# First version of a software-pipelined two-layer graph kernel: factored Gram attention, adjacency mixing and two layer norms, with hand-placed semaphores on five engines

A Trainium2 kernel in raw Bass, reviewed for correctness before it was run.

## The reference

~~~python
import numpy as np
import jax
import jax.numpy as jnp
def _softmax(x, axis=-1):
    return jax.nn.softmax(x, axis=axis)
def _gelu(x):
    return jax.nn.gelu(x, approximate=True)
def _silu(x):
    return jax.nn.silu(x)
def _sigmoid(x):
    return jax.nn.sigmoid(x)
def _layernorm(x, axis=-1, eps=1e-05):
    m = jnp.mean(x, axis=axis, keepdims=True)
    v = jnp.var(x, axis=axis, keepdims=True)
    return (x - m) / jnp.sqrt(v + eps)
def _scatter_add(tgt, idx, src, axis=0):
    return tgt.at[idx].add(src)
def _segment_sum(src, seg, n):
    return jax.ops.segment_sum(src, seg, n)
kernel_name = 'mk_adj_resnorm_d2_adj_r2_c2de1d'
def setup_inputs(seed: int=0):
    np.random.seed(seed)
    _w = jnp.asarray
    def _rec_inputs():
        import jax
        import jax.numpy as jnp
        _gk = jax.random.key(seed)
        x = 7.22e-05 + 1 * jax.random.normal(jax.random.fold_in(_gk, 1), (128, 64, 512), jnp.float32)
        _a = jax.random.bernoulli(jax.random.fold_in(_gk, 2), 0.0625, (64, 64))
        _a = jnp.logical_or(_a, jnp.swapaxes(_a, -1, -2))
        _a = jnp.logical_or(_a, jnp.eye(64, dtype=bool))
        _af = _a.astype(jnp.float32)
        adj = _af
        return (x, adj)
    x, adj = _rec_inputs()
    def _L0_gnn_setup():
        import jax, jax.numpy as jnp
        import numpy as np
        EPS = 1e-08
        def _row_stochastic_causal(A, causal_mask):
            A = A * causal_mask
            deg = jnp.maximum(A.sum(axis=-1, keepdims=True), EPS)
            return A / deg
        key = jax.random.key(seed)
        k = jax.random.split(key, 5)
        B, N, D = (4, 1024, 512)
        s = 1.0 / np.sqrt(D)
        h = jax.random.normal(k[0], (B, N, D), dtype=jnp.float32)
        W_lang = jax.random.normal(k[1], (D, D), dtype=jnp.float32) * s
        W_grav = jax.random.normal(k[2], (D, D), dtype=jnp.float32) * s
        W_V = jax.random.normal(k[3], (D, D), dtype=jnp.float32) * s
        W_O = jax.random.normal(k[4], (D, D), dtype=jnp.float32) * s
        causal_mask = jnp.tril(jnp.ones((N, N), dtype=jnp.float32))
        gate_logit = jnp.zeros((), jnp.float32)
        log_sigma = jnp.zeros((), jnp.float32)
        return {'h': h, 'causal_mask': causal_mask, 'W_lang': W_lang, 'W_grav': W_grav, 'W_V': W_V, 'W_O': W_O, 'gate_logit': gate_logit, 'log_sigma': log_sigma}
    _L0_gnn_all = _L0_gnn_setup()
    _L0_gnn_in = {k: v for k, v in _L0_gnn_all.items() if k in ('W_lang', 'W_grav', 'W_V', 'W_O', 'gate_logit', 'log_sigma')}
    del _L0_gnn_all
    def _L1_gnn_setup():
        import jax, jax.numpy as jnp
        import numpy as np
        DIM = 199
        K_HOP = 3
        def _khop_support(n, k):
            A = np.eye(n, dtype=np.float64)
            idx = np.arange(n)
            A[idx, (idx + 1) % n] = 1.0
            A[(idx + 1) % n, idx] = 1.0
            S = np.linalg.matrix_power(A, k)
            return (S > 0).astype(np.float32)
        key = jax.random.key(seed)
        kx, kk = jax.random.split(key)
        batch, n, f = (128, DIM, 512)
        x = jax.random.normal(kx, (batch, n, f), dtype=jnp.float32)
        support = jnp.asarray(_khop_support(n, K_HOP))
        limit = float(np.sqrt(6.0 / (n + n)))
        kernel = jax.random.uniform(kk, (n, n), minval=-limit, maxval=limit, dtype=jnp.float32)
        bias = jnp.zeros((f,), dtype=jnp.float32)
        return {'x': x, 'support': support, 'kernel': kernel, 'bias': bias}
    _L1_gnn_all = _L1_gnn_setup()
    _L1_gnn_in = {k: v for k, v in _L1_gnn_all.items() if k in ('bias',)}
    del _L1_gnn_all
    return {'x': x, 'adj': adj, 'L0_gnn_W_lang': _L0_gnn_in['W_lang'], 'L0_gnn_W_grav': _L0_gnn_in['W_grav'], 'L0_gnn_W_V': _L0_gnn_in['W_V'], 'L0_gnn_W_O': _L0_gnn_in['W_O'], 'L0_gnn_gate_logit': _L0_gnn_in['gate_logit'], 'L0_gnn_log_sigma': _L0_gnn_in['log_sigma'], 'L1_gnn_bias': _L1_gnn_in['bias']}
def reference(x, adj, L0_gnn_W_lang, L0_gnn_W_grav, L0_gnn_W_V, L0_gnn_W_O, L0_gnn_gate_logit, L0_gnn_log_sigma, L1_gnn_bias):
    import jax
    import jax.numpy as jnp
    def _L0_gnn_ref(h, causal_mask, W_lang, W_grav, W_V, W_O, gate_logit, log_sigma):
        import jax, jax.numpy as jnp
        import numpy as np
        EPS = 1e-08
        def _row_stochastic_causal(A, causal_mask):
            A = A * causal_mask
            deg = jnp.maximum(A.sum(axis=-1, keepdims=True), EPS)
            return A / deg
        z_l = jnp.einsum('bnd,ed->bne', h, W_lang)
        z_g = jnp.einsum('bnd,ed->bne', h, W_grav)
        v = jnp.einsum('bnd,ed->bne', h, W_V)
        N = h.shape[-2]
        not_eye = 1.0 - jnp.eye(N, dtype=h.dtype)
        zn = z_l / jnp.maximum(jnp.linalg.norm(z_l, axis=-1, keepdims=True), EPS)
        A_l = jnp.maximum(jnp.einsum('bnd,bmd->bnm', zn, zn), 0.0) * not_eye
        sq = jnp.sum(z_g * z_g, axis=-1, keepdims=True)
        d2 = jnp.maximum(sq + jnp.swapaxes(sq, -1, -2) - 2.0 * jnp.einsum('bnd,bmd->bnm', z_g, z_g), 0.0)
        sigma = jnp.exp(log_sigma)
        A_g = jnp.exp(-d2 / (2.0 * sigma * sigma)) * not_eye
        K_l = _row_stochastic_causal(A_l, causal_mask)
        K_g = _row_stochastic_causal(A_g, causal_mask)
        w_l = jax.nn.sigmoid(gate_logit)
        K = w_l * K_l + (1.0 - w_l) * K_g
        out = jnp.einsum('bnm,bmd->bnd', K, v)
        return jnp.einsum('bnd,ed->bne', out, W_O)
    def _L1_gnn_ref(x, support, kernel, bias):
        import jax, jax.numpy as jnp
        import numpy as np
        DIM = 199
        K_HOP = 3
        def _khop_support(n, k):
            A = np.eye(n, dtype=np.float64)
            idx = np.arange(n)
            A[idx, (idx + 1) % n] = 1.0
            A[(idx + 1) % n, idx] = 1.0
            S = np.linalg.matrix_power(A, k)
            return (S > 0).astype(np.float32)
        W = support * kernel
        out = jnp.einsum('bnf,nm->bmf', x, W)
        out = out + bias
        return out
    x = _layernorm(x + _L0_gnn_ref(x, adj, L0_gnn_W_lang, L0_gnn_W_grav, L0_gnn_W_V, L0_gnn_W_O, L0_gnn_gate_logit, L0_gnn_log_sigma), axis=-1)
    x = _layernorm(x + _L1_gnn_ref(x, adj, adj, L1_gnn_bias), axis=-1)
    return x
_drawn_inputs = setup_inputs
def setup_inputs(seed=0):
    import zlib
    import numpy as np
    out = dict(_drawn_inputs(seed))
    spreads = {'L1_gnn_bias': (0.0, 0.1)}
    factors = {}
    for name, (base, spread) in spreads.items():
        noise = np.random.default_rng([zlib.crc32(name.encode()), seed]).standard_normal(out[name].shape)
        drawn = base * np.exp(spread * noise) if base else spread * noise
        out[name] = jnp.asarray(drawn.astype(out[name].dtype))
    for name, factor in factors.items():
        out[name] = (out[name] * factor).astype(out[name].dtype)
    return out
~~~

## The kernel

A first version; none has passed the check yet.

The kernel runs both graph layers and both layer norms over 16 blocks of 512 tokens. PE, ACT, DVE, Pool and SP each run their own stream, and block s is projected while s-1 is in attention and s-2 is in mixing. The two score matrices come from W^T W, stored as a half-diagonal upper block triangle, so that a Gram block is P plus its transpose; W_V and W_O are folded into one matrix. Most products run as three fp32r passes over a high and a low part to stay close to fp32. The block-diagonal adjacency with the identity added does the second layer and its residual in one matmul.

~~~python
from contextlib import ExitStack
import concourse.bass as bass
from concourse import mybir
GRAPHS, NODES, DIM = 128, 64, 512
PART = 128
TOKENS = GRAPHS * NODES
BLOCK = 512
NB = TOKENS // BLOCK
TPB = BLOCK // PART
DC = DIM // PART
TRI = DC * (DC + 1) // 2
FILLS = 2 * DC + TPB
RING = 4
EPS = 1e-8
LN_EPS = 1e-5
(SUM_A, SUM_B, DIAG, SQ, SQ_MAX, GRAV_ROWS, DIAG_R, COS_ROWS, DIST, COS, A_LANG, A_GRAV, DEG,
 DEG_MAX, DEG_INV, FACTOR, SCALED, K_A, K_B) = range(1, 20)
ATTN_STEPS = 19
def tri(i, j):
    return (i * DC - i * (i - 1) // 2 + (j - i)) * PART
def build(nc, x, xT, adj, w_lang, w_grav, w_v, w_oT, gate, log_sigma, bias, consts, out):
    fp32, fp32r = mybir.dt.float32, mybir.dt.float32r
    ALU, ACT, AX = mybir.AluOpType, mybir.ActivationFunctionType, mybir.AxisListType
    x_blk = x.rearrange("(s t p) d -> s p t d", t=TPB, p=PART)
    out_blk = out.rearrange("(s t p) d -> s p t d", t=TPB, p=PART)
    with ExitStack() as ctx:
        def sb(name, shape, dt=fp32):
            return ctx.enter_context(nc.sbuf_tensor(name, shape, dt))
        def sem(name):
            return ctx.enter_context(nc.semaphore(name))
        h = sb("h", [PART, TPB, DIM])
        hT = sb("hT", [PART, DC, BLOCK])
        hT_hi = [sb(f"hT_hi{p}", [PART, DC, BLOCK], fp32r) for p in range(2)]
        hT_lo = [sb(f"hT_lo{p}", [PART, DC, BLOCK], fp32r) for p in range(2)]
        UT_hi = sb("UT_hi", [PART, DC, 2, BLOCK], fp32r)
        UT_lo = sb("UT_lo", [PART, DC, 2, BLOCK], fp32r)
        y_hi = [sb(f"y_hi{p}", [PART, TPB, DIM], fp32r) for p in range(2)]
        y_lo = [sb(f"y_lo{p}", [PART, TPB, DIM], fp32r) for p in range(2)]
        U_hi = [sb(f"U_hi{w}", [PART, TRI * PART], fp32r) for w in range(2)]
        U_lo = [sb(f"U_lo{w}", [PART, TRI * PART], fp32r) for w in range(2)]
        MT_hi = sb("MT_hi", [PART, DC, DIM], fp32r)
        MT_lo = sb("MT_lo", [PART, DC, DIM], fp32r)
        PT = sb("PT", [PART, TPB, 2, PART])
        S = sb("S", [PART, 2, TPB, NODES])
        D = sb("D", [PART, 2, TPB, NODES])
        K = sb("K", [PART, TPB, PART])
        KT_hi = sb("KT_hi", [PART, TPB, PART], fp32r)
        KT_lo = sb("KT_lo", [PART, TPB, PART], fp32r)
        r = sb("r", [PART, TPB, DIM])
        h1_hi = sb("h1_hi", [PART, TPB, DIM], fp32r)
        h1_lo = sb("h1_lo", [PART, TPB, DIM], fp32r)
        o = sb("o", [PART, TPB, DIM])
        W1 = sb("W1", [PART, PART])
        W1_hi = sb("W1_hi", [PART, PART], fp32r)
        W1_lo = sb("W1_lo", [PART, PART], fp32r)
        cst = sb("cst", [PART, 2 * PART + NODES])
        ident = cst[:, 0:PART]
        same = cst[:, PART:2 * PART]
        eye = cst[:, 2 * PART:2 * PART + NODES]
        adj2 = sb("adj2", [PART, NODES])
        mask = sb("mask", [PART, NODES])
        bias_b = sb("bias_b", [PART, DIM])
        scal = sb("scal", [PART, 2])
        gain = sb("gain", [PART, 2, TPB])
        wtmp = sb("wtmp", [PART, 4])
        neg_c = sb("neg_c", [PART, 1])
        sq = sb("sq", [PART, 2, TPB])
        rq = sb("rq", [PART, TPB])
        rn = sb("rn", [PART, TPB])
        deg = sb("deg", [PART, 2, TPB])
        minus_half = sb("minus_half", [PART, TPB])
        minus_one = sb("minus_one", [PART, TPB])
        ln_eps = sb("ln_eps", [PART, TPB])
        st = [sb(f"st{n}", [PART, TPB, 6]) for n in range(2)]
        mv = [sb(f"mv{n}", [PART, TPB, 2]) for n in range(2)]
        var_e = [sb(f"var_e{n}", [PART, TPB]) for n in range(2)]
        rstd = [sb(f"rstd{n}", [PART, TPB]) for n in range(2)]
        neg_m = [sb(f"neg_m{n}", [PART, TPB]) for n in range(2)]
        shift = [sb(f"shift{n}", [PART, TPB]) for n in range(2)]
        ring = [ctx.enter_context(nc.psum_tensor(f"ring{b}", [PART, BLOCK], fp32))
                for b in range(RING)]
        lowp = ctx.enter_context(nc.psum_tensor("lowp", [PART, TPB, 2, PART], fp32))
        highp = ctx.enter_context(nc.psum_tensor("highp", [PART, TPB, 2, PART], fp32))
        low2 = lowp[:, :, :, :].rearrange("p (b t) w n -> p b (t w n)", b=2)
        high2 = highp[:, :, :, :].rearrange("p (b t) w n -> p b (t w n)", b=2)
        bcast = high2[:, 0, :].rearrange("p (w t n) -> p w t n", w=2, t=TPB)
        KTp = high2[:, 1, :].rearrange("p (t n) -> p t n", t=TPB)
        w_loaded = [sem(f"w_loaded{n}") for n in range(4)]
        small_loaded = sem("small_loaded")
        hT_loaded = sem("hT_loaded")
        h_loaded = sem("h_loaded")
        out_stored = sem("out_stored")
        w_hi_ready = sem("w_hi_ready")
        w_lo_ready = sem("w_lo_ready")
        act_setup = sem("act_setup")
        dve_setup = sem("dve_setup")
        pool_setup = sem("pool_setup")
        hT_hi_ready = sem("hT_hi_ready")
        hT_lo_ready = sem("hT_lo_ready")
        proj_filled = sem("proj_filled")
        proj_hi = sem("proj_hi")
        proj_lo = sem("proj_lo")
        gram_filled = sem("gram_filled")
        gram_taken = sem("gram_taken")
        pt_filled = sem("pt_filled")
        attn_step = sem("attn_step")
        rnorm_ready = sem("rnorm_ready")
        bcast_filled = sem("bcast_filled")
        exp_ready = sem("exp_ready")
        kt_filled = sem("kt_filled")
        kt_hi_ready = sem("kt_hi_ready")
        kt_lo_ready = sem("kt_lo_ready")
        ky_filled = sem("ky_filled")
        ky_taken = sem("ky_taken")
        stat = [sem(f"stat{n}") for n in range(2)]
        ln_step = [sem(f"ln_step{n}") for n in range(2)]
        h1_ready = sem("h1_ready")
        h1_lo_ready = sem("h1_lo_ready")
        mix_filled = sem("mix_filled")
        mix_taken = sem("mix_taken")
        out_ready = sem("out_ready")
        SMALL_LOADS = 6
        def ge(eng, semaphore, value):
            if not isinstance(value, int) or value > 0:
                eng.wait_ge(semaphore, value)
        def live(s, back):
            return not isinstance(s, int) or 0 <= s - back < NB
        def pipeline(eng, iteration):
            iteration(0, 0)
            iteration(1, 1)
            with eng.Fori(1, NB // 2 - 1) as i:
                iteration(2 * i, 0)
                iteration(2 * i + 1, 1)
            for s in range(NB - 2, NB + 2):
                iteration(s, s % 2)
        block = ctx.enter_context(nc.Block())
        @block.sync
        def _(sp):
            stage = [r, o, h, r]
            for n, w in enumerate([w_lang, w_grav, w_v]):
                sp.dma_start(stage[n][:, :, :], w.rearrange("(c p) d -> p c d", p=PART))\
                    .then_inc(w_loaded[n], 16)
            sp.dma_start(hT[:, :, :], xT[0]).then_inc(hT_loaded, 16)
            sp.dma_start(cst[:, :], consts).then_inc(small_loaded, 16)
            for g in range(2):
                sp.dma_start(adj2[g * NODES:(g + 1) * NODES, :], adj).then_inc(small_loaded, 16)
            sp.dma_start(bias_b[:, :], bias.to_broadcast([PART, DIM])).then_inc(small_loaded, 16)
            sp.dma_start(scal[:, 0:1], gate.to_broadcast([PART, 1])).then_inc(small_loaded, 16)
            sp.dma_start(scal[:, 1:2], log_sigma.to_broadcast([PART, 1])).then_inc(small_loaded, 16)
            sp.wait_ge(w_lo_ready, DC)
            sp.dma_start(r[:, :, :], w_oT.rearrange("(c p) d -> p c d", p=PART))\
                .then_inc(w_loaded[3], 16)
            sp.wait_ge(hT_lo_ready, 1)
            sp.dma_start(hT[:, :, :], xT[1]).then_inc(hT_loaded, 16)
            def iteration(s, p):
                if live(s, -2):
                    sp.wait_ge(hT_lo_ready, s + 2)
                    sp.dma_start(hT[:, :, :], xT[s + 2]).then_inc(hT_loaded, 16)
                if live(s, 2):
                    sp.wait_ge(out_ready, TPB * (s - 1))
                    sp.dma_start(out_blk[s - 2], o[:, :, :]).then_inc(out_stored, 16)
                if live(s, 0):
                    if isinstance(s, int) and s == 0:
                        sp.wait_ge(w_lo_ready, 3 * DC)
                    else:
                        sp.wait_ge(ky_taken, TPB * s)
                    sp.dma_start(h[:, :, :], x_blk[s]).then_inc(h_loaded, 16)
            pipeline(sp, iteration)
            sp.wait_ge(out_stored, 16 * NB)
        @block.tensor
        def _(pe):
            def three_pass(dst, terms, done):
                last = None
                for n, (a_hi, a_lo, b_hi, b_lo) in enumerate(terms):
                    pe.matmul(dst, a_hi, b_hi, start=(n == 0), stop=False)
                    pe.matmul(dst, a_hi, b_lo, start=False, stop=False)
                    last = pe.matmul(dst, a_lo, b_hi, start=False, stop=(n == len(terms) - 1))
                if done is not None:
                    last.then_inc(done, 1)
            fill = 0
            for w in range(2):
                for i in range(DC):
                    ge(pe, proj_lo, fill - RING + 1)
                    terms = []
                    for k in range(DC):
                        sl = slice(i * PART, (i + 1) * PART)
                        terms.append((UT_hi[:, k, w, sl], UT_lo[:, k, w, sl],
                                      UT_hi[:, k, w, i * PART:], UT_lo[:, k, w, i * PART:]))
                    if i == 0:
                        pe.wait_ge(w_lo_ready, DC * (w + 1))
                    three_pass(ring[fill % RING][:, 0:DIM - i * PART], terms, proj_filled)
                    fill += 1
            pe.wait_ge(w_lo_ready, 4 * DC)
            for i in range(DC):
                ge(pe, proj_lo, fill - RING + 1)
                sl = slice(i * PART, (i + 1) * PART)
                three_pass(ring[fill % RING][:, :],
                           [(y_hi[0][:, k, sl], y_lo[0][:, k, sl], y_hi[1][:, k, :], y_lo[1][:, k, :])
                            for k in range(DC)], proj_filled)
                fill += 1
            def project(s, p, w, j):
                n = w * DC + j
                ge(pe, proj_lo, FILLS * (s + 1) + n - RING + 1)
                three_pass(ring[n % RING][:, :],
                           [(U_hi[w][:, tri(i, j):tri(i, j) + PART], U_lo[w][:, tri(i, j):tri(i, j) + PART],
                             hT_hi[p][:, i, :], hT_lo[p][:, i, :]) for i in range(j + 1)], proj_filled)
            def value_tile(s, p, t):
                n = 2 * DC + t
                ge(pe, proj_lo, FILLS * (s + 1) + n - RING + 1)
                sl = slice(t * PART, (t + 1) * PART)
                three_pass(ring[n % RING][:, :],
                           [(hT_hi[p][:, c, sl], hT_lo[p][:, c, sl], MT_hi[:, c, :], MT_lo[:, c, :])
                            for c in range(DC)], proj_filled)
            def iteration(s, p):
                q = 1 - p
                cur, prev, prev2 = live(s, 0), live(s, 1), live(s, 2)
                if cur:
                    pe.wait_ge(hT_lo_ready, s + 1)
                    for j in range(DC - 1):
                        project(s, p, 0, j)
                if prev:
                    pe.wait_ge(gram_taken, s)
                    ge(pe, ky_taken, TPB * (s - 1))
                    for t in range(TPB):
                        for w in range(2):
                            last = pe.transpose(highp[:, t, w, :], PT[:, t, w, :], ident)
                    last.then_inc(pt_filled, 1)
                if cur:
                    project(s, p, 0, DC - 1)
                    for j in range(DC - 1):
                        project(s, p, 1, j)
                if prev:
                    pe.wait_ge(attn_step, ATTN_STEPS * (s - 1) + DIAG_R)
                    pe.matmul(bcast, same, D[:, :, :, :], start=True, stop=True).then_inc(bcast_filled, 1)
                if cur:
                    project(s, p, 1, DC - 1)
                    value_tile(s, p, 0)
                    value_tile(s, p, 1)
                if prev2:
                    if prev:
                        pe.wait_ge(gram_taken, s)
                    for t in range(TPB):
                        pe.wait_ge(h1_lo_ready, TPB * (s - 2) + t + 1)
                        if t >= 2:
                            pe.wait_ge(mix_taken, TPB * (s - 2) + t - 1)
                        three_pass(low2[:, t % 2, :],
                                   [(W1_hi[:, :], W1_lo[:, :], h1_hi[:, t, :], h1_lo[:, t, :])], mix_filled)
                if prev:
                    pe.wait_ge(attn_step, ATTN_STEPS * (s - 1) + K_B)
                    for t in range(TPB):
                        last = pe.transpose(KTp[:, t, :], K[:, t, :], ident)
                    last.then_inc(kt_filled, 1)
                if cur:
                    value_tile(s, p, 2)
                    value_tile(s, p, 3)
                    pe.wait_ge(proj_lo, FILLS * (s + 1) + 2 * DC)
                    ge(pe, mix_taken, TPB * (s - 1))
                    for t in range(TPB):
                        sl = slice(t * PART, (t + 1) * PART)
                        three_pass(lowp[:, t, :, :],
                                   [(hT_hi[p][:, j, sl], hT_lo[p][:, j, sl],
                                     UT_hi[:, j, :, sl], UT_lo[:, j, :, sl]) for j in range(DC)],
                                   gram_filled if t == TPB - 1 else None)
                if prev:
                    pe.wait_ge(kt_lo_ready, s)
                    for t in range(TPB):
                        if t >= 2:
                            pe.wait_ge(ky_taken, TPB * (s - 1) + t - 1)
                        three_pass(high2[:, t % 2, :],
                                   [(KT_hi[:, t, :], KT_lo[:, t, :], y_hi[q][:, t, :], y_lo[q][:, t, :])],
                                   ky_filled)
            pe.wait_ge(small_loaded, 16 * SMALL_LOADS)
            pe.wait_ge(dve_setup, 9)
            pipeline(pe, iteration)
        @block.scalar
        def _(act):
            stage = [r, o, h, r]
            w_hi = [UT_hi[:, :, 0, :], UT_hi[:, :, 1, :], y_hi[0][:, :, :], y_hi[1][:, :, :]]
            def split_weight(n):
                act.wait_ge(w_loaded[n], 16)
                for c in range(DC):
                    act.activation(w_hi[n][:, c, :], stage[n][:, c, :], ACT.Copy).then_inc(w_hi_ready, 1)
            def split_hT(k, p):
                act.wait_ge(hT_loaded, 16 * (k + 1))
                act.activation(hT_hi[p][:, :, :], hT[:, :, :], ACT.Copy).then_inc(hT_hi_ready, 1)
            split_weight(0)
            split_weight(1)
            split_weight(2)
            split_hT(0, 0)
            split_weight(3)
            act.wait_ge(small_loaded, 16 * SMALL_LOADS)
            act.activation(wtmp[:, 0:1], scal[:, 0:1], ACT.Exp, scale=-1.0).then_inc(act_setup, 1)
            act.activation(wtmp[:, 1:2], scal[:, 1:2], ACT.Exp, scale=-2.0).then_inc(act_setup, 1)
            fill = 0
            for w in range(2):
                for i in range(DC):
                    act.wait_ge(proj_filled, fill + 1)
                    act.activation(U_hi[w][:, tri(i, i):tri(i, i) + PART], ring[fill % RING][:, 0:PART],
                                   ACT.Copy, scale=0.5).then_inc(act_setup, 1)
                    if i < DC - 1:
                        act.activation(U_hi[w][:, tri(i, i) + PART:tri(i, i) + (DC - i) * PART],
                                       ring[fill % RING][:, PART:DIM - i * PART], ACT.Copy)\
                            .then_inc(act_setup, 1)
                    fill += 1
            for i in range(DC):
                act.wait_ge(proj_filled, fill + 1)
                act.activation(MT_hi[:, i, :], ring[fill % RING][:, :], ACT.Copy).then_inc(act_setup, 1)
                fill += 1
            def take_hi(s, n, dst):
                act.wait_ge(proj_filled, FILLS * (s + 1) + n + 1)
                act.activation(dst, ring[n % RING][:, :], ACT.Copy).then_inc(proj_hi, 1)
            def norm_tile(k, n, t, dst, src, done):
                act.activation(dst, src, ACT.Identity, bias=shift[n][:, t:t + 1],
                               scale=rstd[n][:, t:t + 1]).then_inc(done, 1)
            def iteration(s, p):
                cur, prev, prev2 = live(s, 0), live(s, 1), live(s, 2)
                def h1_tile(t):
                    if prev2:
                        if t == 0:
                            act.wait_ge(ln_step[0], 4 * (s - 1))
                        norm_tile(s - 2, 0, t, h1_hi[:, t, :], r[:, t, :], h1_ready)
                        norm_tile(s - 2, 0, t, r[:, t, :], r[:, t, :], h1_ready)
                if prev:
                    act.wait_ge(gram_filled, s)
                    act.activation(PT[:, :, :, :], lowp[:, :, :, :], ACT.Copy).then_inc(gram_taken, 1)
                for n in range(2 * DC):
                    if cur:
                        take_hi(s, n, UT_hi[:, n % DC, n // DC, :])
                    if 1 <= n <= TPB:
                        h1_tile(n - 1)
                if prev:
                    act.wait_ge(attn_step, ATTN_STEPS * (s - 1) + DIST)
                    act.activation(S[:, 1, :, :], S[:, 1, :, :], ACT.Exp, scale=neg_c[:, 0:1])\
                        .then_inc(exp_ready, 1)
                if cur:
                    take_hi(s, 2 * DC, y_hi[p][:, 0, :])
                    take_hi(s, 2 * DC + 1, y_hi[p][:, 1, :])
                if live(s, -1):
                    ge(act, gram_filled, s)
                    split_hT(s + 1, 1 - p)
                if prev:
                    act.wait_ge(kt_filled, s)
                    act.activation(KT_hi[:, :, :], KTp, ACT.Copy).then_inc(kt_hi_ready, 1)
                if cur:
                    take_hi(s, 2 * DC + 2, y_hi[p][:, 2, :])
                    take_hi(s, 2 * DC + 3, y_hi[p][:, 3, :])
                if prev2:
                    act.wait_ge(ln_step[1], 4 * (s - 1))
                    for t in range(TPB):
                        norm_tile(s - 2, 1, t, o[:, t, :], o[:, t, :], out_ready)
            act.wait_ge(dve_setup, 9)
            pipeline(act, iteration)
        @block.vector
        def _(dve):
            stage = [r, o, h, r]
            w_hi = [UT_hi[:, :, 0, :], UT_hi[:, :, 1, :], y_hi[0][:, :, :], y_hi[1][:, :, :]]
            w_lo = [UT_lo[:, :, 0, :], UT_lo[:, :, 1, :], y_lo[0][:, :, :], y_lo[1][:, :, :]]
            def split_weight(n):
                for c in range(DC):
                    dve.wait_ge(w_hi_ready, n * DC + c + 1)
                    dve.tensor_tensor(w_lo[n][:, c, :], stage[n][:, c, :], w_hi[n][:, c, :].bitcast(fp32),
                                      ALU.subtract).then_inc(w_lo_ready, 1)
            split_weight(0)
            split_weight(1)
            split_weight(2)
            dve.wait_ge(small_loaded, 16 * SMALL_LOADS)
            dve.wait_ge(pool_setup, 3)
            dve.tensor_tensor(mask[:, :], adj2[:, :], eye, ALU.mult).then_inc(dve_setup, 1)
            dve.wait_ge(dve_setup, 1)
            dve.tensor_tensor(mask[:, :], adj2[:, :], mask[:, :], ALU.subtract).then_inc(dve_setup, 1)
            dve.tensor_tensor(adj2[:, :], adj2[:, :], adj2[:, :], ALU.mult).then_inc(dve_setup, 1)
            dve.wait_ge(dve_setup, 3)
            for g in range(2):
                rows = slice(g * NODES, (g + 1) * NODES)
                dve.tensor_tensor(W1[rows, rows], adj2[rows, :], cst[rows, 2 * PART:2 * PART + NODES],
                                  ALU.add).then_inc(dve_setup, 1)
            dve.wait_ge(dve_setup, 5)
            dve.tensor_copy(W1_hi[:, :], W1[:, :]).then_inc(dve_setup, 1)
            dve.wait_ge(dve_setup, 6)
            dve.tensor_tensor(W1_lo[:, :], W1[:, :], W1_hi[:, :].bitcast(fp32), ALU.subtract)\
                .then_inc(dve_setup, 1)
            split_weight(3)
            dve.wait_ge(act_setup, 2)
            dve.tensor_scalar(neg_c[:, :], wtmp[:, 1:2], -0.5, None, ALU.mult).then_inc(dve_setup, 1)
            dve.tensor_scalar(wtmp[:, 2:3], wtmp[:, 0:1], 1.0, None, ALU.add).then_inc(dve_setup, 1)
            dve.wait_ge(dve_setup, 9)
            dve.reciprocal(wtmp[:, 3:4], wtmp[:, 2:3]).then_inc(dve_setup, 1)
            dve.wait_ge(dve_setup, 10)
            dve.tensor_copy(gain[:, 0, :], wtmp[:, 3:4].to_broadcast([PART, TPB])).then_inc(dve_setup, 1)
            dve.wait_ge(dve_setup, 11)
            dve.tensor_scalar(gain[:, 1, :], gain[:, 0, :], -1.0, 1.0, ALU.mult, ALU.add)\
                .then_inc(dve_setup, 1)
            fill, taken = 0, 2
            for w in range(2):
                for i in range(DC):
                    taken += 1 + (i < DC - 1)
                    dve.wait_ge(act_setup, taken)
                    diag = slice(tri(i, i), tri(i, i) + PART)
                    last = dve.scalar_tensor_tensor(U_lo[w][:, diag], ring[fill % RING][:, 0:PART], 0.5,
                                                    U_hi[w][:, diag].bitcast(fp32), ALU.mult, ALU.subtract)
                    if i < DC - 1:
                        rest = slice(tri(i, i) + PART, tri(i, i) + (DC - i) * PART)
                        last = dve.tensor_tensor(U_lo[w][:, rest], ring[fill % RING][:, PART:DIM - i * PART],
                                                 U_hi[w][:, rest].bitcast(fp32), ALU.subtract)
                    last.then_inc(proj_lo, 1)
                    fill += 1
            for i in range(DC):
                taken += 1
                dve.wait_ge(act_setup, taken)
                dve.tensor_tensor(MT_lo[:, i, :], ring[fill % RING][:, :], MT_hi[:, i, :].bitcast(fp32),
                                  ALU.subtract).then_inc(proj_lo, 1)
                fill += 1
            def take_lo(s, n, dst, hi):
                dve.wait_ge(proj_hi, FILLS * s + n + 1)
                dve.tensor_tensor(dst, ring[n % RING][:, :], hi.bitcast(fp32), ALU.subtract)\
                    .then_inc(proj_lo, 1)
            eye_b = eye.unsqueeze(1).to_broadcast([PART, 2 * TPB, NODES])
            eye_t = eye.unsqueeze(1).to_broadcast([PART, TPB, NODES])
            mask_t = mask[:, :].unsqueeze(1).to_broadcast([PART, TPB, NODES])
            def over_cols(v):
                return v.unsqueeze(2).to_broadcast([PART, v.shape[1], NODES])
            S_all = S[:, :, :, :].rearrange("p w t n -> p (w t) n")
            D_all = D[:, :, :, :].rearrange("p w t n -> p (w t) n")
            sq_all = sq[:, :, :].rearrange("p w t -> p (w t)")
            deg_all = deg[:, :, :].rearrange("p w t -> p (w t)")
            gain_all = gain[:, :, :].rearrange("p w t -> p (w t)")
            def iteration(s, p):
                cur, prev, prev2 = live(s, 0), live(s, 1), live(s, 2)
                def attn(step):
                    dve.wait_ge(attn_step, ATTN_STEPS * (s - 1) + step)
                def take_u(n):
                    if cur:
                        take_lo(s, n, UT_lo[:, n % DC, n // DC, :], UT_hi[:, n % DC, n // DC, :])
                def take_y(t):
                    if cur:
                        take_lo(s, 2 * DC + t, y_lo[p][:, t, :], y_hi[p][:, t, :])
                def statistics(n, k, t, src):
                    dve.bn_stats(st[n][:, t, :], src).then_inc(stat[n], 1)
                def aggregate(n):
                    for t in range(TPB):
                        dve.bn_aggr(mv[n][:, t, :], st[n][:, t, :]).then_inc(stat[n], 1)
                if prev2:
                    dve.wait_ge(stat[0], 2 * TPB * (s - 2) + TPB)
                take_u(0)
                if prev2:
                    aggregate(0)
                take_u(1)
                take_u(2)
                if prev:
                    dve.wait_ge(pt_filled, s)
                    for g in range(2):
                        rows = slice(g * NODES, (g + 1) * NODES)
                        dve.tensor_tensor(S[rows, :, :, :].rearrange("p w t n -> p t w n"),
                                          highp[rows, :, :, rows], PT[rows, :, :, rows], ALU.add)\
                            .then_inc(attn_step, 1)
                    attn(SUM_B)
                    dve.tensor_tensor(D_all, S_all, eye_b, ALU.mult).then_inc(attn_step, 1)
                    attn(DIAG)
                    dve.reduce_sum(sq_all, D_all, AX.X).then_inc(attn_step, 1)
                    attn(SQ)
                    dve.tensor_scalar(rq[:, :], sq[:, 0, :], EPS * EPS, None, ALU.max)\
                        .then_inc(attn_step, 1)
                    dve.scalar_tensor_tensor(S[:, 1, :, :], S[:, 1, :, :], -2.0, over_cols(sq[:, 1, :]),
                                             ALU.mult, ALU.add).then_inc(attn_step, 1)
                take_u(3)
                take_u(4)
                if prev:
                    dve.wait_ge(rnorm_ready, s)
                    dve.tensor_tensor(D[:, 0, :, :], eye_t, over_cols(rn[:, :]), ALU.mult)\
                        .then_inc(attn_step, 1)
                    dve.tensor_tensor(S[:, 0, :, :], S[:, 0, :, :], over_cols(rn[:, :]), ALU.mult)\
                        .then_inc(attn_step, 1)
                take_u(5)
                take_u(6)
                if prev:
                    dve.wait_ge(bcast_filled, s)
                    attn(COS_ROWS)
                    dve.tensor_tensor(S[:, 1, :, :], bcast[:, 1, :, :], S[:, 1, :, :], ALU.add)\
                        .then_inc(attn_step, 1)
                    dve.tensor_tensor(S[:, 0, :, :], bcast[:, 0, :, :], S[:, 0, :, :], ALU.mult)\
                        .then_inc(attn_step, 1)
                    attn(COS)
                    dve.scalar_tensor_tensor(S[:, 0, :, :], S[:, 0, :, :], 0.0, mask_t, ALU.max, ALU.mult)\
                        .then_inc(attn_step, 1)
                take_u(7)
                if prev:
                    dve.wait_ge(exp_ready, s)
                    dve.scalar_tensor_tensor(S[:, 1, :, :], S[:, 1, :, :], 1.0, mask_t, ALU.min, ALU.mult)\
                        .then_inc(attn_step, 1)
                    attn(A_GRAV)
                    dve.reduce_sum(deg_all, S_all, AX.X).then_inc(attn_step, 1)
                    attn(DEG)
                    dve.tensor_scalar(deg_all, deg_all, EPS, None, ALU.max).then_inc(attn_step, 1)
                    attn(DEG_MAX)
                    dve.reciprocal(deg_all, deg_all).then_inc(attn_step, 1)
                    attn(DEG_INV)
                    dve.tensor_tensor(deg_all, deg_all, gain_all, ALU.mult).then_inc(attn_step, 1)
                    attn(FACTOR)
                    dve.tensor_tensor(S_all, S_all, over_cols(deg_all), ALU.mult).then_inc(attn_step, 1)
                    attn(SCALED)
                    for g in range(2):
                        rows = slice(g * NODES, (g + 1) * NODES)
                        dve.tensor_tensor(K[rows, :, rows], S[rows, 0, :, :], S[rows, 1, :, :], ALU.add)\
                            .then_inc(attn_step, 1)
                take_y(0)
                take_y(1)
                if prev2:
                    ge(dve, out_stored, 16 * (s - 2))
                    for t in range(TPB):
                        dve.wait_ge(mix_filled, TPB * (s - 2) + t + 1)
                        dve.tensor_tensor(o[:, t, :], low2[:, t % 2, :], bias_b[:, :], ALU.add)\
                            .then_inc(mix_taken, 1)
                    for t in range(TPB):
                        dve.wait_ge(mix_taken, TPB * (s - 2) + t + 1)
                        statistics(1, s - 2, t, o[:, t, :])
                    dve.wait_ge(stat[1], 2 * TPB * (s - 2) + TPB)
                if prev:
                    dve.wait_ge(kt_hi_ready, s)
                    dve.tensor_tensor(KT_lo[:, :, :], KTp, KT_hi[:, :, :].bitcast(fp32), ALU.subtract)\
                        .then_inc(kt_lo_ready, 1)
                if prev2:
                    aggregate(1)
                take_y(2)
                take_y(3)
                if prev:
                    dve.wait_ge(h_loaded, 16 * s)
                    for t in range(TPB):
                        dve.wait_ge(ky_filled, TPB * (s - 1) + t + 1)
                        dve.tensor_tensor(r[:, t, :], high2[:, t % 2, :], h[:, t, :], ALU.add)\
                            .then_inc(ky_taken, 1)
                    for t in range(TPB):
                        dve.wait_ge(ky_taken, TPB * (s - 1) + t + 1)
                        statistics(0, s - 1, t, r[:, t, :])
            pipeline(dve, iteration)
        @block.gpsimd
        def _(pool):
            pool.memset(W1[:, :], 0.0).then_inc(pool_setup, 1)
            pool.memset(K[:, :, :], 0.0).then_inc(pool_setup, 1)
            pool.memset(minus_half[:, :], -0.5).then_inc(pool_setup, 1)
            pool.memset(minus_one[:, :], -1.0).then_inc(pool_setup, 1)
            pool.memset(ln_eps[:, :], LN_EPS).then_inc(pool_setup, 1)
            pool.wait_ge(pool_setup, 5)
            def split_hT(k, p):
                pool.wait_ge(hT_hi_ready, k + 1)
                pool.tensor_tensor(hT_lo[p][:, :, :], hT[:, :, :], hT_hi[p][:, :, :].bitcast(fp32),
                                   ALU.subtract).then_inc(hT_lo_ready, 1)
            def norm_factors(n, k):
                pool.wait_ge(stat[n], 2 * TPB * (k + 1))
                pool.tensor_tensor(var_e[n][:, :], mv[n][:, :, 1], ln_eps[:, :], ALU.add)\
                    .then_inc(ln_step[n], 1)
                pool.tensor_tensor(neg_m[n][:, :], mv[n][:, :, 0], minus_one[:, :], ALU.mult)\
                    .then_inc(ln_step[n], 1)
                pool.wait_ge(ln_step[n], 4 * k + 2)
                pool.tensor_tensor(rstd[n][:, :], var_e[n][:, :], minus_half[:, :], ALU.pow)\
                    .then_inc(ln_step[n], 1)
                pool.wait_ge(ln_step[n], 4 * k + 3)
                pool.tensor_tensor(shift[n][:, :], neg_m[n][:, :], rstd[n][:, :], ALU.mult)\
                    .then_inc(ln_step[n], 1)
            def iteration(s, p):
                prev, prev2 = live(s, 1), live(s, 2)
                def h1_rest(t):
                    if prev2:
                        pool.wait_ge(h1_ready, 2 * (TPB * (s - 2) + t + 1))
                        pool.tensor_tensor(h1_lo[:, t, :], r[:, t, :], h1_hi[:, t, :].bitcast(fp32),
                                           ALU.subtract).then_inc(h1_lo_ready, 1)
                if prev2:
                    norm_factors(0, s - 2)
                h1_rest(0)
                h1_rest(1)
                if prev:
                    pool.wait_ge(attn_step, ATTN_STEPS * (s - 1) + SQ_MAX)
                    pool.tensor_tensor(rn[:, :], rq[:, :], minus_half[:, :], ALU.pow)\
                        .then_inc(rnorm_ready, 1)
                h1_rest(2)
                h1_rest(3)
                if prev2:
                    norm_factors(1, s - 2)
                if live(s, -1):
                    split_hT(s + 1, 1 - p)
            split_hT(0, 0)
            pipeline(pool, iteration)
def kernel(x, adj, L0_gnn_W_lang, L0_gnn_W_grav, L0_gnn_W_V, L0_gnn_W_O, L0_gnn_gate_logit,
           L0_gnn_log_sigma, L1_gnn_bias):
    import numpy as np
    import concourse.bacc as bacc
    from concourse.bass_utils import run_bass_kernel_spmd
    x = np.ascontiguousarray(x).reshape(TOKENS, DIM)
    same = np.zeros((PART, PART), np.float32)
    for g in range(PART // NODES):
        same[g * NODES:(g + 1) * NODES, g * NODES:(g + 1) * NODES] = 1.0
    arrays = {
        "x": x,
        "xT": np.ascontiguousarray(x.reshape(NB, BLOCK, DC, PART).transpose(0, 3, 2, 1)),
        "adj": np.ascontiguousarray(adj),
        "w_lang": np.ascontiguousarray(L0_gnn_W_lang),
        "w_grav": np.ascontiguousarray(L0_gnn_W_grav),
        "w_v": np.ascontiguousarray(L0_gnn_W_V),
        "w_oT": np.ascontiguousarray(np.asarray(L0_gnn_W_O).T),
        "gate": np.asarray(L0_gnn_gate_logit).reshape(1, 1),
        "log_sigma": np.asarray(L0_gnn_log_sigma).reshape(1, 1),
        "bias": np.ascontiguousarray(L1_gnn_bias).reshape(1, DIM),
        "consts": np.concatenate(
            [np.eye(PART, dtype=np.float32), same,
             np.concatenate([np.eye(NODES, dtype=np.float32)] * (PART // NODES))], axis=1),
    }
    nc = bacc.Bacc("TRN2", target_bir_lowering=False, num_devices=1)
    aps = {n: nc.dram_tensor(n, a.shape, mybir.dt.from_np(a.dtype), kind="ExternalInput").ap()
           for n, a in arrays.items()}
    aps["out"] = nc.dram_tensor("out", (TOKENS, DIM), mybir.dt.float32, kind="ExternalOutput").ap()
    build(nc, **aps)
    res = run_bass_kernel_spmd(nc, [arrays], core_ids=[0])
    return res.results[0]["out"].reshape(GRAPHS, NODES, DIM)
~~~

## The check

The check is the build for the chip, then a run in the instruction-level simulator with its race detector on. The run must end, and the outputs must be finite and agree with the reference within bounds. The ways it can end:

A. it passes
B. a data race: two accesses to the same memory (SBUF, PSUM or DRAM) that nothing orders, a PSUM bank conflict among them
C. a semaphore race: a wait that different increments can meet, or an increment or clear that is not ordered with a wait and can change what the wait sees
D. deadlock or hang: instructions wait on each other for ever, whether the build finds the cycle, the simulator stops, or the run times out
E. NaN or inf turns up in an output or on the way
F. wrong values: finite, but they differ from the reference by more than the check allows
G. a read of memory that was never written or still holds another tile's data, or an access out of bounds
H. the build refuses the kernel: no space, an operand or instruction that the hardware rules do not allow, or a check of the builder such as low-precision accumulation
I. the chip stops the program with an error

## The review, before the run

**Space.** PSUM is four `ring` banks plus two each for `lowp` and `highp`, exactly eight. SBUF sums to about 200 KiB per partition, against roughly 208 usable. It is tight but fits.

**Ring.** Setup makes 8 + 4 = 12 fills, equal to `FILLS`, and 12 % 4 = 0, so `n % RING` stays aligned. Fill F waits `proj_lo` ≥ F-3, so fill F-4 is consumed. DVE reads a bank only after ACT's `proj_hi` (in setup `act_setup`), so the two never share one.

**`lowp`.** Mixing waits `gram_taken` s. Tiles 2 and 3 wait `mix_taken` 4(s-2)+t-1. The next Gram waits `mix_taken` 4(s-1). At s=17 neither the Gram wait nor the `gram_taken` wait exists. There `h1_lo_ready` leads back to DVE's `aggregate(0)`, which follows iteration 16's mix reads, so it is ordered.

**`highp`.** Transposes wait `ky_taken` 4(s-1). `bcast` waits DIAG_R, after both SUM reads. `KTp` waits K_B. The K·y product waits `kt_lo_ready`, after the ACT and DVE reads of bank 7.

**Single-buffered SBUF.**
- `UT_hi`: ACT starts an iteration with `act.wait_ge(gram_filled, s)`, so the old Gram is done; `UT_lo` follows through `proj_hi`.
- `PT`: the Gram waits `proj_lo` 12(s+1)+8, which follows DVE's SUM reads, and ACT's next copy waits that Gram.
- `r`: DVE overwrites it only after all four `mix_filled`, hence after Pool's `h1_lo`.
- `h1_hi`: `take_hi` orders it normally; at s=16 and 17 `ln_step[0]` reaches back to the previous `mix_filled`.
- `o`: `ge(dve, out_stored, 16 * (s - 2))` covers stores through block s-3.
- `h`, `hT`: one DMA in flight each, gated by `ky_taken` and `hT_lo_ready`.
- `K`, `KT_hi`, `KT_lo`, `D`, `rn`, `rq`, `mv`, `rstd`, `shift`: reuse is closed through `kt_hi_ready`, `kt_filled`, `bcast_filled`, `rnorm_ready`, or the mix and store chain.

**Counts.** There are 19 attention increments: two SUMs, fifteen single steps and two K writes. `stat` gives eight per block and `ln_step` four. `dve_setup` ≥ 9 covers `W1_lo` (7) and `neg_c` (8). Every semaphore has a single producing engine or one DMA stream; `small_loaded` is awaited only at its total of 96.

**Same-engine hazards.** The Trainium skill's VectorE page warns that pipeline drain does not make a read-after-write safe. Each dependent DVE step here has an `attn(...)`, `stat`, `ky_taken` or `mix_taken` wait, and Pool waits inside `norm_factors`. Write-after-read in program order is left unguarded, for example `adj2` squared in place and ACT rewriting `r[:, t, :]`. These two should be accepted.

**Deadlock.** The tightest chain is ACT `h1_tile(0)` ← Pool `norm_factors(0)` ← DVE `aggregate(0)` ← `take_u(0)`, all ahead of what depends on it. PE's `bcast` needs DIAG_R, which needs fills 3 and 4, already issued. `split_hT(s+1)` needs SP's load from iteration s-1. The tail s=14..17 drops the right stages. No cycle was found.

**Hardware rules.** No DVE instruction takes two PSUM inputs. SUM uses three free dimensions. Paired SBUF inputs start on the same partition. Outputs stay within a bank. The sequential `start=True` groups in one bank clear bits, not data, as the skill's PSUM page states.

**Maths.** The tri offsets 0, 4, 7, 9 are right. Halved diagonal blocks make P + P^T exact. `lhsT=KT` gives K·y. `adj2` squared plus `eye` gives mixing plus residual. Distances near 1000 make the gravity exponential underflow to zero on both sides, and EPS guards the division.

**Uninitialised reads.** `K` and `W1` are zeroed before their diagonal blocks are written; every other operand is fully written.

**Least trusted.** The build is the open question: Pool `tensor_tensor` with `ALU.pow`, Pool writing fp32r, and the many register-valued waits inside `Fori`. No listed line settles these. After that comes how strictly the detector treats same-engine write-after-read.

Chances: A 0.62, B 0.10, C 0.03, D 0.04, E 0.02, F 0.05, G 0.02, H 0.11, I 0.01.

Forecast: A.

## The result

The version passed the check.

## Why

The version passed, so each risky place is explained here from the listing. No earlier try and no run with a part left out is shown; the broken variants below are not run.

**Ring banks.** Setup fills the ring 8 + 4 = 12 times, which equals `FILLS`, and 12 % 4 = 0, so `n % RING` stays aligned. In the pipeline trips PE refills only after `ge(pe, proj_lo, FILLS * (s + 1) + n - RING + 1)`, when DVE has taken the fill four earlier. DVE in turn waits for ACT's `proj_hi`. The offsets differ on purpose: `proj_filled` and `proj_lo` count setup, while `proj_hi` does not, so `take_lo` uses `FILLS * s + n + 1`. With `s + 1` there, DVE would wait for twelve copies that ACT had not made.

**Interleaving without deadlock.** In DVE's order `take_u(3)` and `take_u(4)` come before the write counted as `DIAG_R`. In PE's order fills 3 to 6 come before the wait for `DIAG_R`. Fill 6 needs only fill 2 consumed, and DVE takes that before it waits for `pt_filled`. Were the `bcast` matmul placed ahead of fill 4, PE would wait for DVE's `DIAG_R` while DVE, through ACT, waited for PE's fill 4.

**`highp`.** Both banks carry the PT transposes and K·y; between those, the first carries `bcast` and the second `KTp`. `DIAG_R` follows both SUM reads. `K_B` follows the `bcast` reads. `pe.wait_ge(kt_lo_ready, s)` follows both reads of `KTp`. `ge(pe, ky_taken, TPB * (s - 1))` closes the loop to the next block. Waiting for `kt_hi_ready` instead would let K·y tile 1 overwrite the bank under DVE's low-part read.

**`lowp`.** Mixing needs `gram_taken`, and the next Gram needs `ge(pe, mix_taken, TPB * (s - 1))`. At s = 17 both waits are absent. The order then comes through `h1_lo_ready`, ACT, Pool and `aggregate(0)`, which DVE issues after its mix reads of trip 16.

**Single buffers.** From trip 1 on, `UT_hi` and `PT` are rewritten only after `act.wait_ge(gram_filled, s)`; at trip 0 that wait is absent, and the overwrite of the setup weights in `UT_hi` is ordered by `proj_filled`. `o` waits `16 * (s - 2)`, exactly the stores of blocks 0 to s-3. One store is in flight at a time, so the shared `out_stored` cannot be met early.

**Same-engine order.** Most DVE results that are read later have a wait on their own increment. At least two do not. The last `gain` write raises `dve_setup` to 12 and nothing waits for 12. The diagonal `U_lo` write carries no increment when a `rest` write follows it. Both rest on later increments of the same engine, and the check accepted them.

**Numerics.** Halved diagonal blocks make P plus its transpose the full Gram matrix. The three passes are meant to keep the cosines, and so their signs, close to fp32, which matters where a row has few positive neighbours before it is normalised.

**Not settled.** With these inputs d2 is near 1000, so the gravity term underflows to zero. `gate_logit` and `log_sigma` are both zero, so a wrong sign in either `scale` would leave the output unchanged. The pass says little about that branch. It also shows no error margin, and it does not show which of the waits are needed.

## On a chip

No run on a chip is shown. Left open are the real accuracy of the fp32r passes, the Exp table and Pool's `ALU.pow`, and whether the places that rely on same-engine order rather than a wait of their own hold in silicon; the Trainium skill's VectorE page (DVE Perf Modes) reports stale same-engine reads between two consecutive instructions with no semaphore. The quadrant hang on that page looks closed by the code, since paired SBUF inputs start on the same partition.

## The review in hindsight

The forecast was right. The deciding steps were the counts: 12 setup fills keeping `n % RING` aligned, 19 attention increments, and the remark that `DIAG_R` "needs fills 3 and 4, already issued". Following the tail trips separately also mattered, because several waits disappear at s = 16 and 17. The builder questions ranked as least trusted, Pool `pow`, Pool writing fp32r and register-valued waits in `Fori`, could not be closed from the listing, and the build accepted them.

Two steps were looser than stated. "Each dependent DVE step here has an `attn(...)`, `stat`, `ky_taken` or `mix_taken` wait" skips `gain`, whose final increment to 12 is never awaited; it is covered only by later waits on the same engine. The review also noted that the gravity exponential underflows to zero, and it did not go on to say that the check is then nearly blind to that branch.

## What to carry to other kernels

In a hand-synchronised pipeline, write down for each counter whether setup contributes to it, and check the first and last trips apart, since for a wait that is skipped there either nothing is left to protect or something else, such as another chain of waits, must give the order. When the engines that serve a small PSUM ring also do side work, list both engines' orders and confirm that every fill a consumer needs before its signal is issued ahead of the producer's wait for that signal. Ask which branches the drawn inputs reach: a term that underflows to zero, or a parameter equal to zero, is hardly tested by a pass.
